# A change to a kernel

A Trainium2 kernel in raw Bass. Each change is traced through the code before it is run; then its result is given, and at the end why.

## The inputs

From the reference program:

~~~python
kernel_name = 'mk_macaron_d1_jaxref_r8_a7a9cc'
~~~

The reference program's inputs, by name, type and shape:

~~~text
L0_attn_x: float32 [8, 512, 128]
L0_attn_w_qkv: float32 [192, 128]
L0_attn_w_proj: float32 [128, 128]
L0_attn_q_gain: float32 [16]
L0_ffn_router_w: float32 [8, 128]
L0_ffn_rg: float32 [8, 128, 512]
L0_ffn_ru: float32 [8, 128, 512]
L0_ffn_rd: float32 [8, 512, 128]
L0_ffn_sg: float32 [128, 1024]
L0_ffn_su: float32 [128, 1024]
L0_ffn_sd: float32 [1024, 128]
~~~

## The kernel

This version passes the check below. Parts that the changes do not touch are left out, as marked.

~~~python
from contextlib import ExitStack
import numpy as np
import concourse.bass as bass
from concourse import mybir
F32 = mybir.dt.float32
F32R = mybir.dt.float32r
BF16 = mybir.dt.bfloat16
U32 = mybir.dt.uint32
ALU = mybir.AluOpType
ACT = mybir.ActivationFunctionType
AX = mybir.AxisListType.X
P = 128
BATCH, SEQ, DIM = 8, 512, 128
TILES = BATCH * SEQ // P
TPB = SEQ // P
CHUNKS = TILES // TPB
NE, TOPK = 8, 2
CAP = int(1.25 * BATCH * SEQ / NE)
ST = CAP // P
HALF = CAP // 2
SLOTS = NE * CAP
IR, IS = 4 * DIM, 8 * DIM
RT, SHT = IR // P, IS // P
NH, NKV, HD = 16, 4, 8
REP = NH // NKV
QKV = (NH + 2 * NKV) * HD
# ... lines 27 to 32 left out
SEG = SHT
assert SEG == 2 * RT
SU = CHUNKS * SEG
UNITS = SU + NE * SEG
AHEAD = 3
SPLITS = 4
# ... lines 39 to 49 stand in the diff
    c[:, C_ID:C_ID + P] = np.eye(P)
    c[:, C_BEFORE:C_BEFORE + P] = i[:, None] < i[None, :]
    c[:, C_MASK_KQ:C_MASK_KQ + P] = np.where(i[None, :] >= i[:, None], 0.0, MASKED)
# ... lines 53 to 56 left out
    sin = np.sin(ang).astype(np.float32).reshape(TPB, P, HD // 2).transpose(1, 0, 2)
    c[:, C_COS:C_COS + 32] = np.concatenate([cos, cos], -1).reshape(P, 32)
    c[:, C_SIN:C_SIN + 32] = np.concatenate([sin, -sin], -1).reshape(P, 32)
# ... lines 60 to 66 stand in the diff
    return c
def late(i, than):
    return not isinstance(i, int) or i >= than
class Steps:
    def __init__(self, eng, sem, start=0):
        self.eng, self.sem, self.at, self.k = eng, sem, start, 0
    def done(self, instruction):
        self.k += 1
        return instruction.then_inc(self.sem, 1)
    def wait(self):
        self.eng.wait_ge(self.sem, self.at + self.k)
    def link(self, instruction):
        self.done(instruction)
        self.wait()
    def enter(self, i, per):
        self.first, self.per = self.at + self.k, per
# ... lines 83 to 86 left out
def bcast(ap, n):
    return ap.unsqueeze(len(ap.shape)).broadcast_to(list(ap.shape) + [n])
def bcast_at(ap, axis, n):
    shape = list(ap.shape)
    return ap.unsqueeze(axis).broadcast_to(shape[:axis] + [n] + shape[axis:])
def build(nc, x_in, consts, w_qkv, w_proj, gain, router_t, rg, ru, rd, sg, su, sd, out):
    with ExitStack() as ctx:
        def sb(name, shape, dt=F32, stack=ctx):
            return stack.enter_context(nc.sbuf_tensor(name, shape, dt))
        def sem(name):
            return ctx.enter_context(nc.semaphore(name))
        xn_dram = nc.dram_tensor("xn_rows", [TILES * P, ROW], F32, kind="Internal").ap()
        y_dram = [nc.dram_tensor(f"y_rows_{f}", [TILES * P + SLOTS, DIM], F32, kind="Internal").ap() for f in range(2)]
        ps = ctx.enter_context(nc.psum_tensor("ps", [P, 8, 512], F32))
        x = sb("x", [P, TILES, DIM])
        cst = sb("cst", [P, C_END])
# ... lines 103 to 108 left out
        gain20 = sb("gain20", [P, NH + NKV])
        wqkv_t = sb("wqkv_t", [P, QKV])
        wproj_t = sb("wproj_t", [P, DIM])
        sg_s = [sb(f"sg_{p}", [P, IS], F32R) for p in ("hi", "lo")]
# ... lines 113 to 134 stand in the diff
            mine.link(dve.tensor_tensor(t, t, v, ALU.mult))
            mine.link(dve.tensor_scalar(t, t, -0.5, 1.5, ALU.mult, ALU.add))
            return dve.tensor_tensor(y, y, t, ALU.mult)
# ... lines 138 to 147 left out
        def ffn(f):
            with ExitStack() as tmp:
                t_ = lambda n, sh, dt=F32: sb(f"{n}_{f}", sh, dt, tmp)
                xn = t_("xn", [P, XR, TPB, DIM])
                xt = [t_("xt_hi", [P, TILES * P], F32R), t_("xt_lo", [P, TILES * P], F32R)]
                s_ = t_("silu", [P, 2, 512])
# ... lines 154 to 168 stand in the diff
                by_e = lambda ap: ap.rearrange("p (t e) -> p t e", e=NE)
                by_ke = lambda ap: ap.rearrange("p (k t e) -> p k t e", k=TOPK, e=NE)
# ... lines 171 to 185 stand in the diff
                    by_w = lambda ap: ap.rearrange("p (a d) -> p a d", d=DIM)
                    tern["wneg"], tern["wabs"] = by_w(second[:, 0:384]), by_w(second[:, 384:768])
                    tern["wb"], tern["wdf"] = by_w(second[:, 768:960].bitcast(BF16)), by_w(second[:, 960:1152].bitcast(BF16))
                PD, LG, PT = 4, 5, 6
                wide = ps[:, PT:PT + 2, :].rearrange("p b c -> p (b c)")[:, 0:CAP]
                parts = ((0, 0), (0, 1), (1, 0))
# ... lines 192 to 207 stand in the diff
                    def _(sp):
                        rg_v = rg.rearrange("e h i -> h e i")
                        ru_v = ru.rearrange("e h i -> h e i")
                        rd_v = rd.rearrange("e (t p) d -> p e t d", p=P)
                        xn_v = xn_dram.rearrange("(t p) r -> p t r", p=P)
# ... lines 213 to 219 stand in the diff
                                sp.wait_ge(S["w_low_d"], (NE - 2) * f + e - 3)
                            sp.dma_start(wraw[u][:, 0, :], rg_v[:, e, :]).then_inc(s_wraw[u], 16)
                            sp.dma_start(wraw[u][:, 1, :], ru_v[:, e, :]).then_inc(s_wraw[u], 16)
                            sp.dma_start(wraw[u][:, 2, :].rearrange("p (t d) -> p t d", d=DIM), rd_v[:, e]).then_inc(s_wraw[u], 16)
                        def store_y(c):
                            sp.wait_ge(S["x_added"], C0 + c + 1)
                            sp.dma_start(y_v[:, TPB * c:TPB * (c + 1), :], x[:, TPB * c:TPB * (c + 1), :]).then_inc(S["y_stored"], 16)
                        if f == 0:
                            x_v = x_in.rearrange("(t p) d -> p t d", p=P)
# ... lines 229 to 248 stand in the diff
                            weights(e)
# ... lines 250 to 257 stand in the diff
                                sp.dma_start(out[i * rows:(i + 1) * rows, :].rearrange("(p r) d -> p (r d)", p=P),
                                             y_dram[f][i * rows:(i + 1) * rows, :].rearrange("(p r) d -> p (r d)", p=P))\
                                    .then_inc(S["out_stored"], 16)
                            sp.wait_ge(S["out_stored"], 64)
                    @block.gpsimd
                    def _(pool):
# ... lines 264 to 309 stand in the diff
                                out=xg[:, j, :], out_offset=None, in_=xn_dram,
# ... lines 311 to 319 stand in the diff
                                pool.wait_ge(S["y_stored"], 16 * CHUNKS * (f + 1))
                                pool.wait_ge(S["lists_kept"], f + 1)
                            else:
                                pool.wait_ge(S["added"], 16 * (f * NJ + ST * e))
                            for s in range(ST):
                                if e < NE - 1:
                                    pool.wait_ge(S["gu_made"], U0 + min(UNITS, SU + SEG * (e + 1) + AHEAD + s + 2))
                                j = ST * e + s
                                pool.indirect_dma_start(
                                    out=y_dram[f], out_offset=bass.IndirectOffsetOnAxis(sidx[:, j:j + 1], 0),
# ... lines 330 to 361 stand in the diff
                        def exponential():
                            act.wait_ge(S["exp_in"], f + 1)
                            act.activation(pr, lg, ACT.Exp).then_inc(S["exp_out"], 1)
                        def silu(n):
                            act.wait_ge(S["gu_made"], U0 + n + 1)
# ... lines 367 to 374 left out
                        def keep(s, half=0):
                            last = SEG * s + (SEG if s < CHUNKS else RT * (half + 1))
                            act.wait_ge(S["down_done"], U0 + last)
                            if half == 0 and s >= 2:
                                before = s - 2
# ... lines 380 to 383 left out
                        def high_rows(e):
# ... lines 385 to 387 left out
                            act.copy(xgt[e % 2][0], wide).then_inc(S["xg_hi"], 1)
                        def high_weights(e, part):
                            act.wait_ge(s_wraw[e % 2], 48 * (f * (NE // 2) + e // 2 + 1))
                            act.wait_ge(S["gu_made" if part == 0 else "down_done"], U0 + SU + SEG * (e - 1))
                            rows = slice(0, 2) if part == 0 else slice(2, 3)
                            act.copy(ws[e % 2][0][:, rows, :], wraw[e % 2][:, rows, :])\
# ... lines 394 to 407 stand in the diff
                            if n % SEG == 6 and n > SU:
                                keep(n // SEG, 0)
                            if n % SEG == 5 and SU - SEG < n < UNITS - SEG:
# ... lines 411 to 419 left out
                    def _(dve):
                        mine = Steps(dve, S["dve_steps"], dve_at[0])
                        if f == 0:
                            for t in range(TILES):
                                if t % (TILES // 4) == 0:
                                    dve.wait_ge(s_x[t // (TILES // 4)], 16)
                                last = dve.bn_stats(st[:, t, :], x[:, t, :])
# ... lines 427 to 436 stand in the diff
                            last.then_inc(S["xn_dve"], 1)
                        def low_x(c):
# ... lines 439 to 445 stand in the diff
                                                           in1=stat[:, 6, :], op0=ALU.mult, op1=ALU.mult))
# ... lines 447 to 453 stand in the diff
                            dve.tensor_copy(mask_qk[:], cst[:, C_MASK_QK:C_MASK_QK + P]).then_inc(S["consts_b"], 1)
                        ekey = bcast_at(cst[:, C_EKEY:C_EKEY + NE], 1, TILES)
                        pos = by_e(ps[:, LG, 256:512])
# ... lines 457 to 459 left out
                            mine.link(dve.tensor_tensor(key, key, ekey, ALU.mult))
                        def pick(k):
# ... lines 462 to 472 stand in the diff
                            elif n == 10:
# ... lines 474 to 497 left out
                            elif n == 17:
# ... lines 499 to 517 stand in the diff
                                mine.link(dve.scalar_tensor_tensor(out=lists[:, 0, :], in0=lists[:, 1, :], scalar=float(P),
                                                                   in1=lists[:, 0, :], op0=ALU.mult, op1=ALU.add))
                                dve.tensor_scalar(gidx[:], lists[:, 0, :], -float(P), 0.0, ALU.add, ALU.max).then_inc(S["listed"], 1)
# ... lines 521 to 524 left out
                        def ternary(i):
# ... lines 526 to 549 left out
                            elif i == 10:
# ... lines 551 to 565 stand in the diff
                                xc = x[:, TPB * s:TPB * (s + 1), :]
                                dve.scalar_tensor_tensor(out=xc, in0=ps[:, PT, :].rearrange("p (t d) -> p t d", d=DIM), scalar=0.5,
                                                         in1=xc, op0=ALU.mult, op1=ALU.add).then_inc(S["x_added"], 1)
                            else:
                                e = s - CHUNKS
                                dve.wait_ge(S["eo_turned"], E0 + e + 1)
                                if e >= 2:
                                    dve.wait_ge(S["added"], 16 * (f * NJ + ST * (e - 1)))
                                dve.tensor_tensor(eon[e % 2], wide.rearrange("p (s d) -> p s d", d=DIM),
                                                  bcast(xg[:, ST * e:ST * (e + 1), DIM + e], DIM), ALU.mult).then_inc(S["eo_made"], 1)
                        def low_rows(e):
# ... lines 577 to 606 stand in the diff
                    @block.tensor
                    def _(pe):
# ... lines 609 to 615 stand in the diff
                                mm = pe.transpose(ps[:, PT + c % 2, j * P:(j + 1) * P], xn[:, c % XR, j, :], ident)
                            mm.then_inc(S["xt_turned"], 1)
                        def logits(c):
                            pe.wait_ge(S["xt_lo"], C0 + c + 1)
                            if f == 0 and c == 0:
                                pe.wait_ge(S["shared_low"], 1)
                            for t in range(TPB * c, TPB * (c + 1)):
                                for j, (a, b) in enumerate(parts):
                                    mm = pe.matmul(ps[:, LG, t * NE:(t + 1) * NE], xt[b][:, t * P:(t + 1) * P], rw_s[a][:],
                                                   start=(j == 0), stop=(j == len(parts) - 1))
                            mm.then_inc(S["lg_made"], 1)
                        def counts():
# ... lines 628 to 632 left out
                            for t in range(TILES - 1):
                                rest = TILES - 1 - t
                                mm = pe.matmul(by_e(ps[:, LG, 256:512])[:, t + 1:, :], ones_b[:], bcast_at(msk[:, t, :], 1, rest),
                                               start=False, stop=(t == TILES - 2))
# ... lines 637 to 646 stand in the diff
                        def gate_up(n):
                            e, k = divmod(n - SU, SEG)
                            if n >= SU:
                                half, t = divmod(k, RT)
                                weights = [[w[:, j, t * P:(t + 1) * P] for w in ws[e % 2]] for j in range(2)]
# ... lines 652 to 658 left out
                            else:
                                c, k = divmod(n, SEG)
                                weights = [[w[:, k * P:(k + 1) * P] for w in ww] for ww in (sg_s, su_s)]
# ... lines 662 to 666 left out
                            for bank, w in enumerate(weights):
                                for j, (a, b) in enumerate(parts):
                                    mm = pe.matmul(ps[:, 2 * (n % 2) + bank, 0:width(n)], w[a], rhs[b], start=(j == 0),
                                                   stop=(j == len(parts) - 1))
                            mm.then_inc(S["gu_made"], 1)
                        def down(n):
                            e, k = divmod(n - SU, SEG)
                            if n >= SU:
# ... lines 675 to 680 left out
                                elif t == 0 and half == 0:
                                    pe.wait_ge(S["kept"], K0 + CHUNKS)
                                n_t = RT
                            else:
                                half, (c, t), n_t = 0, divmod(n, SEG), SEG
# ... lines 686 to 691 stand in the diff
                            for j, (a, b) in enumerate(parts):
                                mm = pe.matmul(ps[:, PD + half, 0:width(n)], w[a], hs[b][:, n % SPLITS, 0:width(n)],
                                               start=(t == 0 and j == 0), stop=(t == n_t - 1 and j == len(parts) - 1))
                            mm.then_inc(S["down_done"], 1)
                        def turn_result(s):
# ... lines 697 to 705 left out
                            for j in range((4 if s < CHUNKS else ST)):
                                mm = pe.transpose(wide[:, j * P:(j + 1) * P], dt_[s % 2][:, j * P:(j + 1) * P], ident)
                            mm.then_inc(S["dt_turned" if s < CHUNKS else "eo_turned"], 1)
                        def turn_rows(e):
# ... lines 710 to 719 left out
                            for j in range(ST):
                                mm = pe.transpose(wide[:, j * P:(j + 1) * P], xg[:, ST * e + j, 0:DIM], ident)
# ... lines 722 to 747 left out
        def attention():
# ... lines 749 to 755 left out
            with ExitStack() as tmp:
                t_ = lambda n, sh, dt=F32: sb(f"a_{n}", sh, dt, tmp)
                HK = NH + NKV
# ... lines 759 to 785 left out
                BO, BM, BX = 4, 5, 6
# ... lines 787 to 836 left out
                NEG_AT = 17
# ... lines 838 to 899 left out
                        def norm(b, p):
                            if late(b, EARLY):
                                pool.wait_ge(A["ms_made"], b + 1)
                                mine.link(pool.tensor_tensor(ms[:, 2, :], ms[:, 1, :], neg_half[:, 0:TPB * HK], ALU.pow))
                                pool.tensor_tensor(rs[:], ms[:, 2, :].rearrange("p (t h) -> p t h", h=HK),
                                                   bcast_at(gain20[:], 1, TPB), ALU.mult).then_inc(A["rs_made"], 1)
# ... lines 906 to 978 left out
                        def norm(b, p):
                            if not late(b, EARLY):
                                act.wait_ge(A["ms_made"], b + 1)
                                act.activation(ms[:, 2, :], ms[:, 0, :], ACT.Sqrt).then_inc(A["roots_made"], 1)
# ... lines 983 to 1014 left out
                        def norm(b, p):
                            if not late(b, EARLY):
                                dve.wait_ge(A["roots_made"], b + 1)
                                mine.link(refine(mine, dve, ms[:, 2, :], ms[:, 1, :], ms[:, 0, :]))
                                dve.tensor_tensor(rs[:], ms[:, 2, :].rearrange("p (t h) -> p t h", h=HK),
                                                  bcast_at(gain20[:], 1, TPB), ALU.mult).then_inc(A["rs_made"], 1)
# ... lines 1021 to 1214 left out
~~~

## The check

Each version is built for the chip and then run in the instruction-level simulator with its race detector on. The run must end, and the outputs must be finite and agree with the reference within bounds. A version can fail by a data race, a semaphore race, a deadlock, NaN or inf, wrong values, a read of memory that it has not written, or a refusal by the build. The simulator fills memory that was never written with NaN and refuses most reads of bytes that still belong to an earlier tile. The race detector takes semaphore waits and drains, with what follows from them, as order. Queue order serves between TensorE's matmuls and transposes, except in the row-tile case below; on another engine it does not order a compute instruction's write after an earlier compute instruction's read, whatever the distance. It also counts as data races, when nothing orders them, two engines on one PSUM bank and 32-partition quadrant, reads included; two matmuls from different row tiles of one tiling mode into one bank and quadrant; and two Pool instructions in which different Q7 cores both read or both write the same 16 partitions, the cores being counted from each operand's start partition. A wait on an engine's compute instruction covers its earlier compute instructions. Most reads of SBUF or PSUM bytes last written under another tensor's name are refused, padding included.

## Change 1, to the kernel above

~~~diff
--- before.py
+++ after.py
@@ -39,11 +39,12 @@
 NJ = NE * ST
 ROW = DIM + NE
 XR = 3
-LIST = 31
-PACE = LIST + 2
+WHOLE = range(SEG, 3 * SEG)
+LIST = 25
+PACE = LIST + 3
 C_ID, C_BEFORE, C_MASK_KQ, C_MASK_QK, C_COS, C_SIN, C_EKEY, C_EOFF = 0, 128, 256, 384, 512, 544, 576, 584
-C_COL, C_J, C_T1, C_PART, C_SPARE = 592, 720, 760, 792, 793
-C_END = 833
+C_COL, C_T1, C_PART, C_SPARE = 592, 720, 752, 753
+C_END = 793
 def constants():
     c = np.zeros((P, C_END), np.float32)
     i = np.arange(P)
@@ -60,7 +61,6 @@
     c[:, C_EKEY:C_EKEY + NE] = NE - np.arange(NE)
     c[:, C_EOFF:C_EOFF + NE] = CAP * np.arange(NE)
     c[:, C_COL:C_COL + P] = np.arange(P)
-    c[:, C_J:C_J + NJ] = P * np.arange(NJ)
     c[:, C_T1:C_T1 + TILES] = 1 + np.arange(TILES)
     c[:, C_PART] = i
     c[:, C_SPARE:C_SPARE + NJ] = TILES * P + P + P * np.arange(NJ)[None, :] + i[:, None]
@@ -113,22 +113,26 @@
         su_s = [sb(f"su_{p}", [P, IS], F32R) for p in ("hi", "lo")]
         sd_s = [sb(f"sd_{p}", [P, SHT, DIM], F32R) for p in ("hi", "lo")]
         rw_s = [sb(f"rw_{p}", [P, NE], F32R) for p in ("hi", "lo")]
+        sd_f = sb("sd_f", [P, SHT, DIM])
         neg_half = sb("neg_half", [P, TPB * (NH + NKV)])
+        tile_b = sb("tile_b", [P, TILES], BF16)
         st = sb("st", [P, TILES, 6])
         stat = sb("stat", [P, 8, TILES])
         mean, rstd, rms2 = stat[:, 0, :], stat[:, 1, :], stat[:, 2, :]
         S = {n: sem(n) for n in (
-            "stats_made", "root_made", "rstd_made", "xn_dve", "xn_pool", "xt_turned", "xt_hi", "xt_lo", "lg_made",
+            "stats_made", "root_made", "rstd_made", "xn_dve", "xn_act", "xt_turned", "xt_hi", "xt_lo", "lg_made",
             "exp_in", "exp_out", "routed", "counted", "weighted", "slots_made", "cols_made", "rows_made", "listing",
-            "listed", "lists_kept", "gu_made", "silu_made", "h_made", "h_hi", "lo_dve", "lo_pool", "down_done",
-            "kept", "dt_turned", "x_added", "xg_turned", "xg_hi", "xg_lo", "w_first", "w_high", "w_high_gu", "w_high_d", "w_low_gu", "w_low_d",
+            "listed", "lists_kept", "gu_made", "silu_made", "h_made", "h_hi", "lo_made", "down_done",
+            "kept", "dt_turned", "x_added", "xg_turned", "xg_hi", "xg_lo", "w_first", "w_first_high", "w_high_gu", "w_high_d", "w_low_gu", "w_low_d",
             "eo_turned", "eo_made", "dve_steps", "rows_measured",
-            "few_loaded", "shared_loaded", "shared_high", "shared_low", "tern_steps", "tern_made", "tern_turned", "tern_kept",
-            "set_up", "consts_b", "xn_stored", "wd_stored", "y_stored", "added", "x_back", "out_stored",
+            "few_loaded", "rest_loaded", "shared_loaded", "shared_high", "shared_low", "tern_steps", "tern_made", "tern_turned", "tern_kept",
+            "set_up", "consts_b", "wd_stored", "y_stored", "added", "out_stored",
         )}
+        s_back = [sem(f"x_back_{c}") for c in range(CHUNKS)]
         s_x = [sem(f"x_loaded_{i}") for i in range(4)]
         s_wraw = [sem(f"expert_weights_loaded_{u}") for u in range(2)]
         s_xg = [sem(f"expert_rows_gathered_{e}") for e in range(NE)]
+        s_xns = [sem(f"xn_stored_{r}") for r in range(XR)]
         dve_at = [0]
         def refine(mine, dve, y, v, t):
             mine.link(dve.tensor_tensor(t, y, y, ALU.mult))
@@ -154,15 +158,17 @@
                 h_ = t_("h", [P, SPLITS, 512])
                 hs = [t_("h_hi", [P, SPLITS, 512], F32R), t_("h_lo", [P, SPLITS, 512], F32R)]
                 dt_ = [t_(f"dt{u}", [P, CAP]) for u in range(2)]
-                wraw = [t_(f"wraw{u}", [P, 3, IR]) for u in range(2)]
+                wraw2 = t_("wraw", [P, 2, 3, IR])
+                wraw = [wraw2[:, u, :, :] for u in range(2)]
+                count_b = wraw2[:].rearrange("p u j i -> p (u j i)")[:, 0:2048].bitcast(BF16).rearrange("p (c t) -> p c t", t=TILES)
                 ws = [[t_(f"w{p}{u}", [P, 3, IR], F32R) for p in ("hi", "lo")] for u in range(2)]
                 lists = t_("lists", [P, 2, NJ])
                 gidx = t_("gidx", [P, NJ], U32)
                 sidx = t_("sidx", [P, NJ], U32)
                 first = t_("first", [P, NJ * ROW])
                 xg = first[:].rearrange("p (j r) -> p j r", r=ROW)
-                col1 = first[:, 0:4096].bitcast(BF16).rearrange("p (k t c) -> p k t c", k=TOPK, c=P)
-                row1 = first[:, 4096:4096 + 1280].bitcast(BF16).rearrange("p (k t j) -> p k t j", k=TOPK, j=NJ)
+                col1 = first[:, 0:4096].bitcast(BF16).rearrange("p (k c t) -> p k c t", k=TOPK, c=P)
+                row1 = first[:, 4096:4096 + 1280].bitcast(BF16).rearrange("p (k j t) -> p k j t", k=TOPK, j=NJ)
                 second = t_("second", [P, 3904])
                 xgt = [[t_(f"xgt{p}{u}", [P, CAP], F32R)[:] for p in ("hi", "lo")] for u in range(2)]
                 eon = [second[:, u * CAP:(u + 1) * CAP].rearrange("p (s d) -> p s d", d=DIM) for u in range(2)]
@@ -171,15 +177,16 @@
                 tables = xn[:].rearrange("p r j d -> p (r j d)")
                 lg, pr, key, slot = (by_e(tables[:, 256 * i:256 * (i + 1)]) for i in range(4))
                 oh = by_ke(tables[:, 1024:1536])
-                fields = second[:, 0:2560].bitcast(BF16).rearrange("p (k t a j) -> p k t a j", k=TOPK, t=TILES, a=2)
+                fields = second[:, 0:2560].bitcast(BF16).rearrange("p (k a j t) -> p k a j t", k=TOPK, t=TILES, a=2)
                 key2 = by_ke(second[:, 2560:3072])
                 msk = by_e(second[:, 3072:3200].bitcast(BF16))
                 wd = by_e(second[:, 3200:3456])
                 sm = second[:, 3456:3840].rearrange("p (i t) -> p i t", t=TILES)
-                whole = second[:, 3840:3904].bitcast(U32).rearrange("p (k t) -> p k t", k=TOPK)
-                wk, place, inner, outer = sm[:, 4:6, :], sm[:, 6:8, :], sm[:, 8:10, :], sm[:, 10:12, :]
+                wk, place = sm[:, 4:6, :], sm[:, 6:8, :]
+                bits = sm[:, 8:12, :].bitcast(U32).rearrange("p (a k) t -> p a k t", a=2)
+                digits = second[:, 3840:3904].bitcast(BF16).rearrange("p (a k t) -> p a k t", a=2, k=TOPK)
                 if f == 0:
-                    raw_g, raw_u, raw_d = first[:, 0:IS], first[:, IS:2 * IS], first[:, 2 * IS:3 * IS].rearrange("p (t d) -> p t d", d=DIM)
+                    raw_g, raw_u = first[:, 0:IS], first[:, IS:2 * IS]
                     raw_r = t_("raw_r", [P, NE])
                     wn = t_("wn", [P, 3, DIM])
                     tern = {n: t_(n, [P, 3, 2], dt) for n, dt in (("wsc", F32), ("wscb", BF16), ("wthr", F32))}
@@ -192,16 +199,17 @@
                 U0, C0, E0 = f * UNITS, f * CHUNKS, f * NE
                 K0 = f * (CHUNKS + 2 * NE)
                 width = lambda n: 512 if n < SU else HALF
-                POOL_LOW = range(7, 19)
-                n_pool = len(POOL_LOW)
+                n_split = UNITS - len(WHOLE)
                 def wait_low(eng, n):
-                    if n in POOL_LOW:
-                        eng.wait_ge(S["lo_pool"], f * n_pool + n - POOL_LOW.start + 1)
-                    else:
-                        before = n - max(0, min(n, POOL_LOW.stop) - POOL_LOW.start)
-                        eng.wait_ge(S["lo_dve"], f * (UNITS - n_pool) + before + 1)
+                    eng.wait_ge(S["lo_made"], f * n_split + n - max(0, min(n, WHOLE.stop) - WHOLE.start) + 1)
+                def high_count(n):
+                    return f * n_split + n - max(0, min(n, WHOLE.stop) - WHOLE.start) + 1
                 def wait_xn(eng, c):
-                    eng.wait_ge(*((S["xn_dve"], 2 * f + c + 1) if c < 2 else (S["xn_pool"], (CHUNKS - 2) * f + c - 1)))
+                    eng.wait_ge(S["xn_dve"], C0 + c + 1)
+                    if c >= 2:
+                        eng.wait_ge(S["xn_act"], (CHUNKS - 2) * f + c - 1)
+                def wait_stored(eng, c):
+                    eng.wait_ge(s_xns[c % XR], 16 * (f * len(range(c % XR, CHUNKS, XR)) + c // XR + 1))
                 kept_of = lambda s: K0 + s + 1 if s < CHUNKS else K0 + CHUNKS + 2 * (s - CHUNKS) + 2
                 with nc.Block() as block:
                     @block.sync
@@ -213,7 +221,9 @@
                         y_v = y_dram[f][0:TILES * P, :].rearrange("(t p) d -> p t d", p=P)
                         def weights(e):
                             u = e % 2
-                            if 2 <= e < 4:
+                            if e < 2:
+                                sp.wait_ge(S["cols_made"], 2 * (f + 1))
+                            elif e < 4:
                                 sp.wait_ge(S["w_first"], 2 * f + e - 1)
                             elif e >= 4:
                                 sp.wait_ge(S["w_low_gu"], (NE - 2) * f + e - 3)
@@ -229,20 +239,23 @@
                             for i in range(4):
                                 part = slice(i * TILES // 4, (i + 1) * TILES // 4)
                                 sp.dma_start(x[:, part, :], x_v[:, part, :]).then_inc(s_x[i], 16)
-                            for to, what in ((cst[:], consts), (wn[:, 0, :], w_qkv[0:P, :]), (wn[0:64, 1, :], w_qkv[P:QKV, :]),
+                            sp.dma_start(cst[:], consts).then_inc(S["few_loaded"], 16)
+                            sp.wait_ge(S["shared_loaded"], 64)
+                            for to, what in ((wn[:, 0, :], w_qkv[0:P, :]), (wn[0:64, 1, :], w_qkv[P:QKV, :]),
                                              (wn[64:P, 1, :], w_qkv[0:64, :]), (wn[:, 2, :], w_proj),
                                              (gain20[:, 0:NH], gain.partition_broadcast(P))):
-                                sp.dma_start(to, what).then_inc(S["few_loaded"], 16)
-                        for e in range(2):
-                            weights(e)
+                                sp.dma_start(to, what).then_inc(S["rest_loaded"], 16)
                         for c in range(CHUNKS):
                             wait_xn(sp, c)
-                            sp.dma_start(xn_v[:, TPB * c:TPB * (c + 1), 0:DIM], xn[:, c % XR, :, :]).then_inc(S["xn_stored"], 16)
+                            sp.dma_start(xn_v[:, TPB * c:TPB * (c + 1), 0:DIM], xn[:, c % XR, :, :]).then_inc(s_xns[c % XR], 16)
                         store_y(0)
                         sp.wait_ge(S["weighted"], f + 1)
                         sp.dma_start(xn_v[:, :, DIM:ROW], wd).then_inc(S["wd_stored"], 16)
                         for c in range(1, CHUNKS):
                             store_y(c)
+                            if c == 1:
+                                weights(0)
+                                weights(1)
                             if c in (3, 4):
                                 weights(c - 1)
                         for e in range(4, NE):
@@ -250,8 +263,9 @@
                         sp.wait_ge(S["added"], 16 * NJ * (f + 1))
                         if f == 0:
                             for c in range(CHUNKS):
-                                sp.dma_start(x[:, TPB * c:TPB * (c + 1), :], y_v[:, TPB * c:TPB * (c + 1), :]).then_inc(S["x_back"], 16)
-                                sp.wait_ge(S["x_back"], 16 * (c + 1))
+                                sp.dma_start(x[:, TPB * c:TPB * (c + 1), :], y_v[:, TPB * c:TPB * (c + 1), :]).then_inc(s_back[c], 16)
+                            for c in range(CHUNKS):
+                                sp.wait_ge(s_back[c], 16)
                         else:
                             rows = TILES * P // 4
                             for i in range(4):
@@ -264,46 +278,26 @@
                         if f == 0:
                             pool.memset(neg_half[:], -0.5)
                             pool.memset(ones_b[:], 1.0)
-                            pool.memset(gain20[:, NH:], 1.0).then_inc(S["set_up"], 1)
+                            pool.memset(gain20[:, NH:], 1.0)
+                            pool.wait_ge(S["few_loaded"], 16)
+                            pool.tensor_copy(tile_b[:], cst[:, C_T1:C_T1 + TILES])
                             for i, (lo, raw, hi) in enumerate(((rw_s[1], raw_r, rw_s[0]), (sg_s[1], raw_g, sg_s[0]),
-                                                               (su_s[1], raw_u, su_s[0]), (sd_s[1], raw_d, sd_s[0]))):
+                                                               (su_s[1], raw_u, su_s[0]), (sd_s[1], sd_f, sd_s[0]))):
                                 pool.wait_ge(S["shared_high"], i + 1)
                                 pool.tensor_tensor(lo[:], raw[:], hi[:], ALU.subtract).then_inc(S["shared_low"], 1)
-                        def norm(c):
-                            pool.wait_ge(S["rstd_made"], f + 1)
-                            if c >= XR:
-                                pool.wait_ge(S["xt_turned"], C0 + c - XR + 1)
-                                pool.wait_ge(S["xn_stored"], 16 * (C0 + c))
-                            for j in range(TPB):
-                                t = TPB * c + j
-                                last = pool.tensor_scalar(xn[:, c % XR, j, :], x[:, t, :], stat[:, 0, t:t + 1], stat[:, 1, t:t + 1],
-                                                          ALU.subtract, ALU.mult)
-                            last.then_inc(S["xn_pool"], 1)
-                        def low(n):
-                            pool.wait_ge(S["h_hi"], U0 + n + 1)
-                            if n >= SPLITS:
-                                pool.wait_ge(S["down_done"], U0 + n - SPLITS + 1)
-                            pool.tensor_tensor(hs[1][:, n % SPLITS, :], h_[:, n % SPLITS, :], hs[0][:, n % SPLITS, :], ALU.subtract)\
-                                .then_inc(S["lo_pool"], 1)
-                        def columns():
-                            pool.wait_ge(S["slots_made"], f + 1)
-                            if f == 0:
-                                pool.wait_ge(S["few_loaded"], 96)
-                            for k in range(TOPK):
-                                for t in range(TILES):
-                                    one = pool.tensor_scalar(col1[:, k, t, :], cst[:, C_COL:C_COL + P], inner[:, k, t:t + 1], None,
-                                                             ALU.is_equal)
-                                    if t % 16 == 15:
-                                        one.then_inc(S["cols_made"], 1)
+                        pool.tensor_copy(count_b, bcast(cst[:, C_COL:C_COL + P], TILES)).then_inc(S["set_up"], 1)
                         def first_weights(e):
                             pool.wait_ge(s_wraw[e], 48 * (f * (NE // 2) + 1))
-                            pool.tensor_copy(ws[e][0][:], wraw[e][:]).then_inc(S["w_high"], 1)
-                            pool.wait_ge(S["w_high"], 2 * f + e + 1)
-                            pool.tensor_tensor(ws[e][1][:], wraw[e][:], ws[e][0][:], ALU.subtract).then_inc(S["w_first"], 1)
+                            pool.tensor_copy(ws[e][0][:], wraw[e][:]).then_inc(S["w_first_high"], 1)
+                            pool.wait_ge(S["w_first_high"], 2 * f + e + 1)
+                            for i in range(3):
+                                last = pool.tensor_tensor(ws[e][1][:, i, :], wraw[e][:, i, :], ws[e][0][:, i, :], ALU.subtract)
+                            last.then_inc(S["w_first"], 1)
                         def gather(j):
                             if j == 0:
                                 pool.wait_ge(S["listed"], f + 1)
-                                pool.wait_ge(S["xn_stored"], 16 * CHUNKS * (f + 1))
+                                for c in range(CHUNKS - XR, CHUNKS):
+                                    wait_stored(pool, c)
                                 pool.wait_ge(S["wd_stored"], 16 * (f + 1))
                             pool.wait_ge(S["gu_made"], U0 + PACE + j)
                             pool.indirect_dma_start(
@@ -311,9 +305,9 @@
                                 in_offset=bass.IndirectOffsetOnAxis(gidx[:, j:j + 1], 0), bounds_check=TILES * P - 1, oob_is_err=False,
                             ).then_inc(s_xg[j // ST], 16)
                         def split_low(e):
-                            pool.wait_ge(S["w_high_gu"], (NE - 2) * f + e - 1)
-                            pool.tensor_tensor(ws[e % 2][1][:, 0:2, :], wraw[e % 2][:, 0:2, :], ws[e % 2][0][:, 0:2, :], ALU.subtract)\
-                                .then_inc(S["w_low_gu"], 1)
+                            pool.wait_ge(S["w_high_d"], (NE - 2) * f + e - 1)
+                            pool.tensor_tensor(ws[e % 2][1][:, 2, :], wraw[e % 2][:, 2, :], ws[e % 2][0][:, 2, :], ALU.subtract)\
+                                .then_inc(S["w_low_d"], 1)
                         def add_rows(e):
                             pool.wait_ge(S["eo_made"], E0 + e + 1)
                             if e == 0:
@@ -330,32 +324,39 @@
                                     in_=eon[e % 2][:, s, :], in_offset=None, bounds_check=TILES * P + SLOTS - 1, oob_is_err=True,
                                     compute_op=ALU.add,
                                 ).then_inc(S["added"], 16)
-                        for c in range(2, CHUNKS):
-                            norm(c)
-                        for n in POOL_LOW:
-                            low(n)
-                        columns()
+                                if s == 1 and e + 3 < NE:
+                                    split_low(e + 3)
                         for e in range(2):
                             first_weights(e)
                         for j in range(NJ):
                             gather(j)
+                        split_low(2)
                         for e in range(NE):
-                            if e + 2 < NE:
-                                split_low(e + 2)
                             add_rows(e)
                     @block.scalar
                     def _(act):
                         if f == 0:
-                            for to, what in ((raw_r[:], router_t), (raw_g[:], sg), (raw_u[:], su),
-                                             (raw_d[:], sd.rearrange("(t p) d -> p t d", p=P))):
+                            act.dma_start(raw_r[:], router_t).then_inc(S["shared_loaded"], 16)
+                            act.wait_ge(s_x[1], 16)
+                            for to, what in ((raw_g, sg), (raw_u, su), (sd_f[:], sd.rearrange("(t p) d -> p t d", p=P))):
                                 act.dma_start(to, what).then_inc(S["shared_loaded"], 16)
                             act.wait_ge(S["shared_loaded"], 64)
-                            for hi, raw in ((rw_s[0], raw_r), (sg_s[0], raw_g), (su_s[0], raw_u), (sd_s[0], raw_d)):
+                            for hi, raw in ((rw_s[0], raw_r), (sg_s[0], raw_g), (su_s[0], raw_u), (sd_s[0], sd_f)):
                                 act.copy(hi[:], raw[:]).then_inc(S["shared_high"], 1)
                         act.wait_ge(S["stats_made"], 2 * f + 1)
                         act.activation(rstd, stat[:, 3, :], ACT.Sqrt).then_inc(S["root_made"], 1)
                         act.wait_ge(S["stats_made"], 2 * f + 2)
                         act.activation(rms2, stat[:, 5, :], ACT.Sqrt).then_inc(S["root_made"], 1)
+                        def norm(c):
+                            act.wait_ge(S["rstd_made"], f + 1)
+                            if c >= XR:
+                                act.wait_ge(S["xt_turned"], C0 + c - XR + 1)
+                                wait_stored(act, c - XR)
+                            for j in range(2):
+                                t = TPB * c + j
+                                last = act.activation(xn[:, c % XR, j, :], x[:, t, :], ACT.Identity, bias=stat[:, 3, t:t + 1],
+                                                      scale=stat[:, 1, t:t + 1])
+                            last.then_inc(S["xn_act"], 1)
                         def high_x(c):
                             act.wait_ge(S["xt_turned"], C0 + c + 1)
                             act.copy(xt[0][:, c * 512:(c + 1) * 512], ps[:, PT + c % 2, :]).then_inc(S["xt_hi"], 1)
@@ -394,14 +395,17 @@
                                 .then_inc(S["w_high_gu" if part == 0 else "w_high_d"], 1)
                         for n in range(UNITS + 3):
                             if n == 0:
+                                norm(2)
                                 high_x(0)
                             if n + 1 < CHUNKS:
                                 high_x(n + 1)
+                            if n + 3 < CHUNKS:
+                                norm(n + 3)
                             if n < UNITS:
                                 silu(n)
                             if n == 9:
                                 exponential()
-                            if 1 <= n <= UNITS:
+                            if 1 <= n <= UNITS and n - 1 not in WHOLE:
                                 high(n - 1)
                             if n % SEG == 2 and n > SEG:
                                 keep(n // SEG - 1, int(n >= SU + SEG))
@@ -427,10 +431,14 @@
                             mine.link(last)
                         join_stats(dve, mine, S["stats_made"])
                         dve.wait_ge(S["root_made"], 2 * f + 1)
-                        refine(mine, dve, rstd, stat[:, 6, :], stat[:, 7, :]).then_inc(S["rstd_made"], 1)
-                        dve.wait_ge(S["rstd_made"], f + 1)
+                        mine.link(refine(mine, dve, rstd, stat[:, 6, :], stat[:, 7, :]))
+                        dve.scalar_tensor_tensor(out=stat[:, 3, :], in0=mean, scalar=-1.0, in1=rstd, op0=ALU.mult, op1=ALU.mult)\
+                           .then_inc(S["rstd_made"], 1)
                         def norm(c):
-                            for j in range(TPB):
+                            if c >= XR:
+                                dve.wait_ge(S["xt_turned"], C0 + c - XR + 1)
+                                wait_stored(dve, c - XR)
+                            for j in range(0 if c < 2 else 2, TPB):
                                 t = TPB * c + j
                                 last = dve.tensor_scalar(xn[:, c % XR, j, :], x[:, t, :], stat[:, 0, t:t + 1], stat[:, 1, t:t + 1],
                                                          ALU.subtract, ALU.mult)
@@ -439,7 +447,7 @@
                             dve.wait_ge(S["xt_hi"], C0 + c + 1)
                             dve.tensor_tensor(xt[1][:, c * 512:(c + 1) * 512], ps[:, PT + c % 2, :],
                                               xt[0][:, c * 512:(c + 1) * 512], ALU.subtract).then_inc(S["xt_lo"], 1)
-                        for c in range(2):
+                        for c in range(3):
                             norm(c)
                         mine.link(dve.tensor_tensor(stat[:, 6, :], rstd, rstd, ALU.mult))
                         mine.link(dve.scalar_tensor_tensor(out=stat[:, 7, :], in0=stat[:, 4, :], scalar=1.0 / DIM,
@@ -447,7 +455,7 @@
                         mine.link(dve.tensor_scalar(stat[:, 6, :], stat[:, 7, :], EPS_RMS, None, ALU.add))
                         dve.reciprocal(stat[:, 5, :], stat[:, 6, :]).then_inc(S["stats_made"], 1)
                         if f == 0:
-                            dve.wait_ge(S["few_loaded"], 96)
+                            dve.wait_ge(S["few_loaded"], 16)
                             dve.tensor_copy(ident_b[:], cst[:, C_ID:C_ID + P])
                             dve.tensor_copy(before_b[:], cst[:, C_BEFORE:C_BEFORE + P])
                             dve.tensor_copy(mask_kq[:], cst[:, C_MASK_KQ:C_MASK_KQ + P])
@@ -462,11 +470,13 @@
                             mine.link(dve.tensor_reduce(sm[:, 2, :], key, AX, ALU.max))
                             mine.link(dve.tensor_tensor(oh[:, k, :, :], bcast(sm[:, 2, :], NE), ekey, ALU.is_equal))
                         def route(n):
-                            if n == 8:
+                            if n == 4:
                                 dve.wait_ge(S["root_made"], 2 * f + 2)
                                 mine.link(refine(mine, dve, rms2, stat[:, 6, :], stat[:, 7, :]))
+                            elif n == 8:
                                 dve.wait_ge(S["lg_made"], C0 + CHUNKS)
-                                dve.wait_ge(S["xn_stored"], 16 * CHUNKS * (f + 1))
+                                for c in range(CHUNKS - XR, CHUNKS):
+                                    wait_stored(dve, c)
                                 mine.link(dve.tensor_tensor(lg, by_e(ps[:, LG, 0:256]), bcast(rms2, NE), ALU.mult))
                                 mine.link(dve.tensor_reduce(sm[:, 3, :], lg, AX, ALU.max))
                                 dve.tensor_tensor(lg, lg, bcast(sm[:, 3, :], NE), ALU.subtract).then_inc(S["exp_in"], 1)
@@ -499,19 +509,23 @@
                                 dve.wait_ge(S["weighted"], f + 1)
                                 mine.link(dve.tensor_tensor(key2, oh, bcast_at(slot, 1, TOPK), ALU.mult))
                                 mine.link(dve.tensor_reduce(place, key2, AX, ALU.add))
-                                mine.link(dve.tensor_copy(whole, place))
-                                mine.link(dve.tensor_scalar(whole, whole, P - 1, None, ALU.bitwise_and))
-                                dve.tensor_copy(inner, whole).then_inc(S["slots_made"], 1)
-                                mine.link(dve.tensor_tensor(outer, place, whole, ALU.subtract))
-                            elif n in (18, 19):
-                                k = n - 18
-                                mine.link(dve.tensor_tensor(row1[:, k, :, :], bcast_at(cst[:, C_J:C_J + NJ], 1, TILES),
-                                                            bcast(outer[:, k, :], NJ), ALU.is_equal))
-                            elif n in (20, 21):
-                                k = n - 20
-                                dve.tensor_scalar(fields[:, k, :, 0, :], row1[:, k, :, :], cst[:, C_PART:C_PART + 1], None, ALU.mult)
-                                dve.tensor_tensor(fields[:, k, :, 1, :], row1[:, k, :, :], bcast(cst[:, C_T1:C_T1 + TILES], NJ), ALU.mult)\
+                            elif n == 18:
+                                mine.link(dve.tensor_copy(bits[:, 1, :, :], place))
+                                mine.done(dve.tensor_scalar(bits[:, 0, :, :], bits[:, 1, :, :], P - 1, None, ALU.bitwise_and))
+                                mine.link(dve.tensor_scalar(bits[:, 1, :, :], bits[:, 1, :, :], 7, None, ALU.logical_shift_right))
+                                mine.link(dve.tensor_copy(digits, bits))
+                                dve.wait_ge(S["set_up"], f + 1)
+                            elif n in (19, 20):
+                                k = n - 19
+                                mine.link(dve.tensor_tensor(row1[:, k, :, :], count_b[:, 0:NJ, :], bcast_at(digits[:, 1, k, :], 1, NJ),
+                                                            ALU.is_equal))
+                                dve.tensor_scalar(fields[:, k, 0, :, :], row1[:, k, :, :], cst[:, C_PART:C_PART + 1], None, ALU.mult)
+                                dve.tensor_tensor(fields[:, k, 1, :, :], row1[:, k, :, :], bcast_at(tile_b[:], 1, NJ), ALU.mult)\
                                    .then_inc(S["rows_made"], 1)
+                            elif n in (21, 22):
+                                k = n - 21
+                                dve.tensor_tensor(col1[:, k, :, :], count_b, bcast_at(digits[:, 0, k, :], 1, P), ALU.is_equal)\
+                                   .then_inc(S["cols_made"], 1)
                             elif n == LIST + 1:
                                 dve.wait_ge(S["listing"], f + 1)
                                 mine.link(dve.tensor_copy(lists[:], ps[:, 7, 0:2 * NJ].rearrange("p (a j) -> p a j", a=2)))
@@ -551,15 +565,17 @@
                                 dve.tensor_copy(wn[:], wb[:]).then_inc(S["tern_made"], 1)
                         def hidden(n):
                             dve.wait_ge(S["silu_made"], U0 + n + 1)
-                            if n >= SPLITS:
+                            if n - SPLITS in WHOLE:
+                                dve.wait_ge(S["down_done"], U0 + n - SPLITS + 1)
+                            elif n >= SPLITS:
                                 wait_low(dve, n - SPLITS)
                             w = width(n)
                             dve.tensor_tensor(h_[:, n % SPLITS, 0:w], ps[:, 2 * (n % 2) + 1, 0:w], s_[:, n % 2, 0:w], ALU.mult)\
                                 .then_inc(S["h_made"], 1)
                         def low(n):
-                            dve.wait_ge(S["h_hi"], U0 + n + 1)
+                            dve.wait_ge(S["h_hi"], high_count(n))
                             w, r = width(n), n % SPLITS
-                            dve.tensor_tensor(hs[1][:, r, 0:w], h_[:, r, 0:w], hs[0][:, r, 0:w], ALU.subtract).then_inc(S["lo_dve"], 1)
+                            dve.tensor_tensor(hs[1][:, r, 0:w], h_[:, r, 0:w], hs[0][:, r, 0:w], ALU.subtract).then_inc(S["lo_made"], 1)
                         def receive(s):
                             if s < CHUNKS:
                                 dve.wait_ge(S["dt_turned"], C0 + s + 1)
@@ -577,30 +593,34 @@
                             dve.wait_ge(S["xg_hi"], E0 + e + 1)
                             dve.tensor_tensor(xgt[e % 2][1], wide, xgt[e % 2][0], ALU.subtract).then_inc(S["xg_lo"], 1)
                         def low_weights(e):
-                            dve.wait_ge(S["w_high_d"], (NE - 2) * f + e - 1)
-                            dve.tensor_tensor(ws[e % 2][1][:, 2, :], wraw[e % 2][:, 2, :], ws[e % 2][0][:, 2, :], ALU.subtract)\
-                               .then_inc(S["w_low_d"], 1)
+                            dve.wait_ge(S["w_high_gu"], (NE - 2) * f + e - 1)
+                            dve.tensor_tensor(ws[e % 2][1][:, 0:2, :], wraw[e % 2][:, 0:2, :], ws[e % 2][0][:, 0:2, :], ALU.subtract)\
+                               .then_inc(S["w_low_gu"], 1)
                         for n in range(UNITS + 4):
                             if n == 0:
                                 low_x(0)
                             if n + 1 < CHUNKS:
                                 low_x(n + 1)
+                            if n + 3 < CHUNKS:
+                                norm(n + 3)
                             if n < UNITS:
                                 hidden(n)
-                            if 1 <= n <= UNITS and n - 1 not in POOL_LOW:
+                            if 1 <= n <= UNITS and n - 1 not in WHOLE:
                                 low(n - 1)
                             route(n)
+                            if f == 0 and n == 40:
+                                dve.wait_ge(S["rest_loaded"], 80)
                             if f == 0 and 40 <= n <= 50:
                                 ternary(n - 40)
                             if n % SEG == 3 and n > SEG:
                                 receive(n // SEG - 1)
                             if n % SEG == 5 and SU - SEG < n < UNITS - SEG:
                                 low_rows((n - SU) // SEG + 1)
-                                if (n - SU) // SEG + 1 >= 2:
-                                    low_weights((n - SU) // SEG + 1)
+                            if n % SEG == 2 and SU < n < UNITS - SEG and (n - SU) // SEG + 1 >= 2:
+                                low_weights((n - SU) // SEG + 1)
                         if f == 0:
                             for c in range(CHUNKS):
-                                dve.wait_ge(S["x_back"], 16 * (c + 1))
+                                dve.wait_ge(s_back[c], 16)
                                 for t in range(TPB * c, TPB * (c + 1)):
                                     dve.bn_stats(st[:, t, :], x[:, t, :]).then_inc(S["rows_measured"], 1)
                         dve_at[0] = mine.at + mine.k
@@ -609,7 +629,7 @@
                         def turn_x(c):
                             wait_xn(pe, c)
                             if f == 0 and c == 0:
-                                pe.wait_ge(S["few_loaded"], 96)
+                                pe.wait_ge(S["few_loaded"], 16)
                             if c >= 2:
                                 pe.wait_ge(S["xt_lo"], C0 + c - 1)
                             for j in range(TPB):
@@ -637,10 +657,10 @@
                             mm.then_inc(S["counted"], 1)
                         def list_slots(part):
                             k, h = divmod(part, 2)
-                            pe.wait_ge(S["cols_made"], 4 * f + part + 1)
+                            pe.wait_ge(S["cols_made"], 2 * f + k + 1)
                             pe.wait_ge(S["rows_made"], 2 * f + k + 1)
                             for t in range(16 * h, 16 * (h + 1)):
-                                mm = pe.matmul(ps[:, 7, 0:2 * NJ], col1[:, k, t, :], fields[:, k, t, :, :].rearrange("p a j -> p (a j)"),
+                                mm = pe.matmul(ps[:, 7, 0:2 * NJ].rearrange("p (a j) -> p a j", a=2), col1[:, k, :, t], fields[:, k, :, :, t],
                                                start=(part == 0 and t == 0), stop=(part == 3 and t == TILES - 1))
                             if part == 3:
                                 mm.then_inc(S["listing"], 1)
@@ -686,6 +706,13 @@
                                 w = [w[:, t, :] for w in sd_s]
                                 if f == 0 and n == 0:
                                     pe.wait_ge(S["shared_low"], 4)
+                                if n in WHOLE:
+                                    if t == 0:
+                                        pe.wait_ge(S["kept"], K0 + c)
+                                    pe.wait_ge(S["h_made"], U0 + n + 1)
+                                    pe.matmul(ps[:, PD, :], sd_f[:, t, :], h_[:, n % SPLITS, :], start=(t == 0), stop=(t == SEG - 1))\
+                                      .then_inc(S["down_done"], 1)
+                                    return
                                 if t == 0 and c > 0:
                                     pe.wait_ge(S["kept"], K0 + c)
                             wait_low(pe, n)
~~~

### Trace

1. Hunks in diff order.
- Constants: `WHOLE = range(SEG, 3 * SEG)`, LIST 25, PACE 28; C_J removed, C_END 793.
- Allocations: sd_f and tile_b added. Semaphores: xn_act, lo_made, w_first_high, rest_loaded, s_back and s_xns.
- `wraw2`, with `count_b` over its first 2048 words. col1, row1 and fields get t innermost. `bits` and `digits` replace whole, inner and outer.
- wait_low and wait_xn rewritten; high_count and wait_stored added.
- Sync: weights(0), weights(1) moved behind cols_made; five loads moved to rest_loaded; x_back per chunk.
- Pool: norm, low and columns removed; count_b, tile_b and split_low(d) added.
- Scalar: norm halves added, high skipped in WHOLE.
- Vector: bias row stat[:, 3], norm halves, routing at n 18 to 22, hidden and low waits, low_weights on gate/up.
- Tensor: list_slots with strided operands, fp32 down path in WHOLE.

2. Constants. SEG is 8, CHUNKS 8, SU 64, UNITS 128, NJ 40. C_COL spans 592..719, C_T1 720..751, C_PART is 752, C_SPARE spans 753..792, and C_END is 793. Nothing printed still names C_J. The offsets tile exactly.

3. Does the count table fit in wraw2? It has 2·3·512 = 3072 words; 2048 words give 4096 bf16, which is 128·32. Pool writes it from `bcast(cst[:, C_COL:C_COL + P], TILES)`, shape [P,128,32], value c at (c, t). Integers up to 127 are exact in bf16. Its readers at n = 19 to 22 follow `dve.wait_ge(S["set_up"], f + 1)`. The loads that overwrite it wait `cols_made, 2 * (f + 1)`, whose second increment is at n = 22. Those loads sit after store_y(1), which needs receive(1) at n = 19, so Sync does not hold up the producer. Closed.

4. Does `first` hold live raw weights when row1 or col1 is written? raw_g and raw_u occupy words 0..2047. Scalar reads them and raises shared_high; Pool waits on that and subtracts; set_up is a later Pool instruction. Vector's set_up wait at n = 18 precedes row1 and col1, so both readers are covered.

5. Semaphore counts for WHOLE = 8..23. n_split is 112. high(n) is called outside WHOLE only, 112 times a pass. high_count(7) = 8, high_count(24) = 24-16+1 = 9, high_count(127) = 112. wait_low gives the same numbers for lo_made. For f = 1 the base is 112. They agree.

6. Is h_ overwritten early? hidden(12) has n-4 = 8 in WHOLE and waits down_done U0+9, which follows the PE read of slot 0. hidden(27) waits down_done for 23. hidden(28) uses wait_low(24), lo_made 9, whose producer waited on Scalar's high copy. hidden(8) uses wait_low(4), count 5. Good at each edge.

7. The fp32 down path: `pe.matmul(ps[:, PD, :], sd_f[:, t, :], h_[:, n % SPLITS, :]` has both operands fp32 in SBUF, 512 output columns and one bank. h_ is guarded by `h_made, U0 + n + 1`. sd_f is loaded before shared_loaded 64, then shared_high and shared_low 4, awaited by PE at n = 0. Each chunk starts with t = 0 and waits kept K0+c. Scalar no longer waits h_made inside high for those units; whether silu(n) may overwrite s_ depends on waits in lines that are left out.

8. Norm halves. Chunks 0 and 1 are wholly Vector's; from chunk 2 Scalar does j = 0, 1 and Vector j = 2, 3. wait_xn takes both semaphores: xn_dve C0+c+1 and xn_act 6f+c-1. At c = 3, ring slot 0 waits xt_turned C0+1 and s_xns[0] at 16; at c = 7, slot 1 waits 32 for chunk 4. Identity computes rstd·x + (-mean·rstd), with stat[:, 3] written under rstd_made; Scalar's earlier read of that row was covered by root_made. The tables over xn are written at n = 8 after chunks 5, 6 and 7 are stored. Closed.

9. Routing at n = 18. Lines:
`mine.link(dve.tensor_copy(bits[:, 1, :, :], place))`
`mine.done(dve.tensor_scalar(bits[:, 0, :, :], bits[:, 1, :, :], P - 1, None, ALU.bitwise_and))`
`mine.link(dve.tensor_scalar(bits[:, 1, :, :], bits[:, 1, :, :], 7, None, ALU.logical_shift_right))`
The first link increments and waits, so the AND reads finished data. The AND reads bits[:, 1] and writes bits[:, 0]. What separates its read from the shift's write of bits[:, 1]? `done` counts and does `instruction.then_inc(self.sem, 1)`; the wait is in `wait`, which `link` calls and `done` does not. So the Vector queue holds AND then shift with nothing between.

10. Could the two rows be disjoint? bits is `sm[:, 8:12, :]` split "(a k)" with k = 2: a = 0 is rows 8, 9 and a = 1 is rows 10, 11. The AND reads rows 10, 11 and the shift writes rows 10, 11: the same bytes. Could queue order serve? The check states that on an engine other than TensorE it does not order a write after an earlier read. The wait in the shift's link comes after the shift. This is an unordered write after read on every schedule.

11. Remaining places. At n = 19, row1 is linked before the fields read it; digits is linked after the bits. cols_made 2f+k+1 and rows_made 2f+k+1 match list_slots. fields holds 5120 bf16 in 2560 words. rest_loaded has five DMAs, 80. low_weights runs at n = 74, 82, ..., 114 for e = 2..7, six w_low_gu; split_low runs for 2 and then 3..7, six w_low_d. Weight reloads for e ≥ 4 wait both. The Scalar positions of high_weights are left out, so the cycle through split_low(e + 3) cannot be fully traced, though receive(2), the first to need added rows, comes only at n = 91.

12. Weighing: the counts and overlays close on printed lines. The AND/shift pair on bits[:, 1] is certain in the first pass at n = 18, and no wait covers it. Values would likely still be right, since the later writer trails the reader, but the detector counts it. The forecast is a data race reported there.

Verdict before the run: it fails with a data race (chance of passing: 8 in 100).

### Result

The version passed the check. It also gave the right result on a Trainium2 chip.

## Why change 1 passed

A near version failed with a semaphore race:

~~~text
SemaphoreRace: Activation (I-557) waits for semaphore $153 xn_stored >= 16, which can be met by SP (I-64) (incremented it to 16) and also by SP (I-66) (incremented it to 32): on hardware the wait may pass after either.
~~~

From that version to this one (the hunks that bear on the fault; 3 others are left out):

~~~diff
--- before.py
+++ after.py
@@ -133,4 +133,5 @@
         s_wraw = [sem(f"expert_weights_loaded_{u}") for u in range(2)]
         s_xg = [sem(f"expert_rows_gathered_{e}") for e in range(NE)]
+        s_xns = [sem(f"xn_stored_{r}") for r in range(XR)]
         dve_at = [0]
         def refine(mine, dve, y, v, t):
@@ -208,4 +209,6 @@
                     if c >= 2:
                         eng.wait_ge(S["xn_act"], (CHUNKS - 2) * f + c - 1)
+                def wait_stored(eng, c):
+                    eng.wait_ge(s_xns[c % XR], 16 * (f * len(range(c % XR, CHUNKS, XR)) + c // XR + 1))
                 kept_of = lambda s: K0 + s + 1 if s < CHUNKS else K0 + CHUNKS + 2 * (s - CHUNKS) + 2
                 with nc.Block() as block:
@@ -245,5 +248,5 @@
                         for c in range(CHUNKS):
                             wait_xn(sp, c)
-                            sp.dma_start(xn_v[:, TPB * c:TPB * (c + 1), 0:DIM], xn[:, c % XR, :, :]).then_inc(S["xn_stored"], 16)
+                            sp.dma_start(xn_v[:, TPB * c:TPB * (c + 1), 0:DIM], xn[:, c % XR, :, :]).then_inc(s_xns[c % XR], 16)
                         store_y(0)
                         sp.wait_ge(S["weighted"], f + 1)
@@ -348,5 +352,5 @@
                             if c >= XR:
                                 act.wait_ge(S["xt_turned"], C0 + c - XR + 1)
-                                act.wait_ge(S["xn_stored"], 16 * (C0 + c - XR + 1))
+                                wait_stored(act, c - XR)
                             for j in range(2):
                                 t = TPB * c + j
@@ -434,5 +438,5 @@
                             if c >= XR:
                                 dve.wait_ge(S["xt_turned"], C0 + c - XR + 1)
-                                dve.wait_ge(S["xn_stored"], 16 * (C0 + c - XR + 1))
+                                wait_stored(dve, c - XR)
                             for j in range(0 if c < 2 else 2, TPB):
                                 t = TPB * c + j
~~~

The place most open to failure is reuse of the three `xn` slots. `norm(3)` overwrites slot 0, so of the stores it needs only store 0 finished.

In the near version Scalar's wait was `16 * (C0 + c - XR + 1)`, which is 16 at f = 0, c = 3. Stores 0 and 1 add to one `xn_stored` with no wait for store 0 between them. That fits the message: I-557 wants 16, and I-64 (to 16) or I-66 (to 32) can meet it. The DMA page gives the rule: two DMAs in flight on one semaphore can fill each other's count, so one semaphore is needed per slot in flight.

Here `.then_inc(s_xns[c % XR], 16)` gives slot 0 stores 0, 3 and 6. Store 3 is issued after `wait_xn(sp, 3)`, whose `xn_act` and `xn_dve` counts come from norms that already ran `wait_stored(…, 0)`. One slot therefore never has two stores in flight. The slots end the pass at 48, 48 and 32, and the waits for chunks 5, 6 and 7 ask for 32, 48 and 48. In pass f = 1 the first wait on slot 0 asks for 64.

The kernel before the change waited `16 * (C0 + c)`, the total of every store issued so far. The next store needed that chunk's norm, so one semaphore was sound there.

The trace in hindsight. Steps 9 and 10 read the code rightly, but step 12 went wrong. It turned `mine.done(...)` on the AND, followed by the shift into `bits[:, 1, :, :]`, into a data race reported there. The missing wait is real, and the check's wording supports the report, yet the run made none. The stated rule and the result disagree here. A likely reason is that the shift itself reads the bytes it overwrites, but no message or line confirms that. For the chip, the Vector page describes a pipeline flush between ops but adds that an op that is not held starts earlier, and its measured staleness is a read after a write; step 12 itself noted that the writer trails the reader, but took the detector to count the pair all the same.

Step 8 computed the right thresholds (16, 32) but closed without asking which increments could meet them. `wait_xn` before each store, with `wait_stored` in both norms, answers that in printed code.

Step 11 misnames a call: at n = 91 it is `receive(10)`, expert 2, not `receive(2)`.

To carry over. When a change lets a wait ask for an earlier DMA than the newest one issued, check that each later DMA that adds to the same semaphore is ordered after that wait or after the increments it counts; one semaphore per buffer slot works where each reuse of the slot waits for its previous store.
